# A change to a kernel

A Trainium2 kernel in raw Bass. Each change is traced through the code before it is run; then its result is given, and at the end why.

## The inputs

The reference program's inputs, by name, type and shape:

~~~text
L0_attn_x: float32 [2, 2048, 256]
L0_attn_Wqkv_w: float32 [768, 256]
L0_attn_Wqkv_b: float32 [768]
L0_attn_proj: float32 [24, 16]
L0_attn_out_w: float32 [256, 256]
L0_attn_out_b: float32 [256]
L0_ffn_cn_w1: float32 [256, 256]
L0_ffn_cn_b1: float32 [256]
L0_ffn_cn_w2: float32 [256, 128]
L0_ffn_cn_b2: float32 [128]
L0_ffn_cn_w3: float32 [128, 64]
L0_ffn_cn_b3: float32 [64]
L0_ffn_cn_w4: float32 [64, 1]
L0_ffn_cn_b4: float32 [1]
L0_ffn_gc_w1: float32 [256, 128]
L0_ffn_gc_b1: float32 [128]
L0_ffn_gc_w2: float32 [128, 64]
L0_ffn_gc_b2: float32 [64]
L0_ffn_gc_w3: float32 [64, 1]
L0_ffn_gc_b3: float32 [1]
L0_ffn_adaptive_range: float32 [1]
~~~

## The kernel

This version passes the check below. Parts that the changes do not touch are left out, as marked.

~~~python
from contextlib import ExitStack
from math import sqrt
import concourse.bass as bass
from concourse import mybir
ds = bass.ds
ALU = mybir.AluOpType
ACT = mybir.ActivationFunctionType
F32 = mybir.dt.float32
F16 = mybir.dt.float16
BF16 = mybir.dt.bfloat16
AX_X = mybir.AxisListType.X
P = 128
# ... lines 13 to 15 left out
D1, D2, D3 = 256, 128, 64
# ... lines 17 to 21 left out
HEADS, DH, FEAT = 16, 16, 24
STAGE_COLS = 4 * 512 + 8 * FEAT + 128 + 6
KEPT_COLS = 512 + 256 + 256
def macaron_kernel(nc, x_in, attn_rows, attn_kept_in, ffn_packed, out):
    BATCH, SEQ, DM = x_in.shape
    NBLK = BATCH * SEQ // P
    BLK_B = SEQ // P
    HALVES = DM // P
    TILE = 512
    TILES_B = SEQ // TILE
    BLK_T = TILE // P
    CYCLES = 3
    MCH = D1 // P
    assert HALVES == 2 and DM == 256 and D2 == P and D3 == 64 and SEQ % TILE == 0
    x_blocks = x_in.rearrange("b (n p) c -> p (b n) c", p=P)
    out_blocks = out.rearrange("b (n p) c -> p (b n) c", p=P)
    with ExitStack() as keep:
        def sb(name, shape, dt, scope=keep):
            return scope.enter_context(nc.sbuf_tensor(name, shape, dt))
        def psum(name, shape, scope, dt=F32):
            return scope.enter_context(nc.psum_tensor(name, shape, dt))
# ... lines 43 to 49 stand in the diff
        eps_col = sb("eps_col", [P, 1], F32)
        stats = sb("stats", [P, NBLK, 6], F32)
        packed = sb("packed", [P, PACKED_COLS], F32)
        def part(name):
            at, width = PACKED[name]
            return packed[:, at:at + width]
        w1 = part("w1").rearrange("p (k n) -> p k n", k=HALVES)
        w2 = part("w2").rearrange("p (k n) -> p k n", k=MCH)
# ... lines 58 to 66 left out
        x_loaded = [sem(f"x_loaded{i}", keep) for i in range(STEPS)]
        loaded = sem("loaded", keep)
        constants = sem("constants", keep)
# ... lines 70 to 75 left out
        def make_constants(pool):
            nc.gpsimd.memset(ident[:, :], 0.0).then_inc(constants, 1)
            nc.gpsimd.memset(twist_sign[:, :], 1.0).then_inc(constants, 1)
# ... lines 79 to 86 left out
        def ffn_weights(mark):
            mark(nc.vector.tensor_scalar(w1[:, 1, :], w1[:, 1, :], twist_sign[:, 0:1], None, ALU.mult))
            nc.vector.tensor_scalar(g1[:, 1, :], g1[:, 1, :], twist_sign[:, 0:1], None, ALU.mult)
            nc.vector.tensor_copy(w4_rep[:, :], w4.broadcast_to([P, P]))
            nc.vector.tensor_copy(g3_rep[:, :], g3.broadcast_to([D3, P]))
            nc.vector.tensor_scalar(b4_half[:, :], b4_half[:, :], 0.5, None, ALU.mult)
# ... lines 93 to 100 stand in the diff
            TILES = BATCH * TILES_B
            assert CYCLES == 3 and TILES_B == 4 and BATCH == 2 and MCH == HALVES == 2
            HALF = TILE // 2
# ... lines 104 to 106 left out
            assert sorted(order) == [(t, c) for t in range(TILES) for c in range(CYCLES)]
            units_at = {-1: [(0, 0), (1, 0)], 0: [(0, 1), (2, 0)], 1: [(1, 1), (3, 0)], 2: [(2, 1)], 3: [(3, 1)],
                        8: [(4, 0)], 9: [(4, 1)], 10: [(5, 0)], 11: [(5, 1)], 12: [(6, 0)], 13: [(6, 1)],
# ... lines 110 to 115 stand in the diff
            finished_at = {}
            for t in range(TILES_B):
                n = order.index((t, CYCLES - 1)) + 4
# ... lines 119 to 139 left out
            def slot(tile):
                return tile % TILES_B
            def source(blk):
                return x_tok[:, blk + (1 if first else 0), :]
# ... lines 144 to 150 stand in the diff
                c_times = sb(name + "_c_times", [P, MCH, TILE], F32, scope)
                act1 = sb(name + "_act1", [P, MCH, TILE], F32, scope)
                act2 = sb(name + "_act2", [P, TILE], F32, scope)
                act3 = sb(name + "_act3", [P, HALF], F32, scope)
                gate = sb(name + "_gate", [P, 2, TILE], F32, scope)
# ... lines 156 to 160 left out
                GAINS = TILES_B if last else 2
# ... lines 162 to 172 left out
                std = start["std"] if start else sb(name + "_std", [P, NBLK], F32, scope)
                rstd = start["rstd"] if start else sb(name + "_rstd", [P, NBLK], F32, scope)
                ps1 = psum(name + "_ps1", [P, MCH, TILE], scope)
                ps2 = psum(name + "_ps2", [P, TILE], scope)
                ps3 = psum(name + "_ps3", [P, TILE], scope)
                ps4 = psum(name + "_ps4", [P, 2, TILE], scope)
                ps_turn = psum(name + "_ps_turn", [P, 2, 2, DM], scope)
# ... lines 180 to 186 stand in the diff
                mean_parts = sem(name + "_mean_parts", scope)
                g_prod = sem(name + "_g_prod", scope)
                g_act = sem(name + "_g_act", scope)
                base_parts = sem(name + "_base_parts", scope)
                unit_done = sem(name + "_unit_done", scope)
                unit_kept = sem(name + "_unit_kept", scope)
                l2_done = sem(name + "_l2_done", scope)
                l3_done = sem(name + "_l3_done", scope)
                l4_done = sem(name + "_l4_done", scope)
                gelu1_done = sem(name + "_gelu1_done", scope)
                gelu2_done = sem(name + "_gelu2_done", scope)
                gelu3_done = sem(name + "_gelu3_done", scope)
                gate_done = sem(name + "_gate_done", scope)
                tok_done = sem(name + "_tok_done", scope)
                c_done = sem(name + "_c_done", scope)
                inner = sem(name + "_inner", scope)
                y_done = sem(name + "_y_done", scope)
                gains_done = sem(name + "_gains_done", scope)
                shift_done = sem(name + "_shift_done", scope)
                final_done = sem(name + "_final_done", scope)
                stored = [sem(f"{name}_stored{i}", scope) for i in range(2)] if last else None
                if first:
                    stage.update(yz=yz, y_next=y_next, ps1=ps1, ps2=ps2, ps3=ps3, ps4=ps4, ps_turn=ps_turn,
# ... lines 210 to 217 stand in the diff
                    return row.unsqueeze(1).broadcast_to([P, MCH, TILE])
                def quarters(rows):
                    return rows.rearrange("p (q c) -> p q c", q=4)
                with nc.Block() as block:
                    @block.tensor
                    def _(pe):
                        def fill(times, bank):
                            for _ in range(times):
                                nc.tensor.matmul(bank[:, 0:HALF], w1[:, 0, 0:P], w1[:, 0, :], start=True, stop=True)
                        def turn_normed(tile):
                            if tile >= STARTED:
# ... lines 229 to 235 stand in the diff
                                                                xn_tok(tile)[:, 2 * pair + j, h * P:(h + 1) * P],
                                                                ident[:, :])
                                m.then_inc(xn_turned, 1)
                        def global_layer(b, layer):
                            at = slice(b, b + 1)
                            bank = ps4[:, 1, HALF + 8:HALF + 9] if b == 0 else ps_turn[:, 0, 0, 0:1]
# ... lines 242 to 249 left out
                                                      stop=True) if layer == 1 else
                                     nc.tensor.matmul(bank, g3_rep[:, :], gact2[:, at], start=True,
                                                      stop=True))
# ... lines 253 to 267 stand in the diff
                            if j == 0:
                                pe.wait_ge(g_act, 3)
                            else:
# ... lines 271 to 290 left out
                        def second_layer(j):
                            for k in range(MCH):
                                pe.wait_ge(gelu1_done, MCH * j + k + 1)
                                if k == 0 and j > 0:
                                    pe.wait_ge(gelu2_done, j)
                                nc.tensor.matmul(ps2[:, :], w2[:, k, :], act1[:, k, :], start=(k == 0),
                                                 stop=(k == MCH - 1)).then_inc(l2_done, 1)
# ... lines 298 to 300 left out
                        if not start:
                            pe.wait_ge(w_ready, 1)
# ... lines 303 to 333 left out
                        if first:
                            stage["tensor"](pe)
                    @block.scalar
                    def _(act):
                        def keep_normed(tile):
                            for pair in range(2):
                                act.wait_ge(xn_turned, tile * 2 + pair + 1)
# ... lines 341 to 347 stand in the diff
                            at = slice(b, b + 1)
                            bank = ps4[:, 1, HALF + 8:HALF + 9] if b == 0 else ps_turn[:, 0, 0, 0:1]
                            act.wait_ge(g_prod, 3 * b + layer + 1)
# ... lines 351 to 357 left out
                        def deviations(part):
                            low, high = parts[part]
                            act.wait_ge(stats_done, 2 * high if first else high - (BLK_B if start else 0))
                            nc.scalar.activation(std[:, low:high], moments[:, low:high, 1], ACT.Sqrt,
                                                 bias=eps_col[:, 0:1]).then_inc(std_done, 1)
                        def keep_unit(tile, which):
                            u = unit_order.index((tile, which))
                            if tile >= TILES_B:
# ... lines 366 to 372 stand in the diff
                            if c == 0:
                                act.wait_ge(unit_kept, kept_count(tile, 0))
                            else:
                                act.wait_ge(y_done, y_count(tile, c - 1))
                            if n > 0:
                                act.wait_ge(l2_done, MCH * (n - 1) + m_ch + 1)
                            src = yz[:, slot(tile), 0, m_ch, :] if c == 0 else y_next[:, slot(tile), m_ch, :]
                            nc.scalar.activation(act1[:, m_ch, :], src, ACT.Gelu,
                                                 bias=b1[:, m_ch:m_ch + 1]).then_inc(gelu1_done, 1)
                        def gates(j):
                            tile, c = order[j]
                            act.wait_ge(l4_done, j + 1)
                            if c < CYCLES - 1:
# ... lines 386 to 388 left out
                                nc.scalar.activation(gate[:, i % 2, :].rearrange("p (h q) -> p h q", h=2), ps4[:, :, 0:HALF],
                                                     ACT.Tanh, bias=b4_half[:, 0:1], scale=0.5).then_inc(gate_done, 1)
                            nc.scalar.activation(t_tok[:, tile, c, :].rearrange("p (h i) -> p h i", h=2), ps4[:, :, HALF:HALF + 2],
                                                 ACT.Tanh, bias=b4_half[:, 0:1], scale=0.5).then_inc(tok_done, 1)
                        def shift(tile, blocks=range(BLK_T)):
# ... lines 394 to 396 left out
                            for i in blocks:
                                old, new = quarters(source(tile * BLK_T + i)), quarters(shifted[:, tile % SHIFTS, i, :])
                                for at, bias in ((slice(0, None, 3), 3), (slice(1, 3), 4)):
                                    nc.scalar.activation(new[:, at, :], old[:, at, :], ACT.Identity,
                                                         bias=gains[:, tile % GAINS, bias, i:i + 1],
                                                         scale=gains[:, tile % GAINS, 0, i:i + 1]).then_inc(shift_done, 1)
# ... lines 403 to 417 left out
                        for n in range(JOBS + 4):
# ... lines 419 to 436 left out
                            if 1 <= n < JOBS + 1:
                                j = n - 1
                                act.wait_ge(l2_done, MCH * (j + 1))
# ... lines 440 to 460 left out
                    if first:
                        @block.gpsimd
                        def _(pool):
                            make_constants(pool)
                            pool.wait_ge(xn_ready, TILES_B)
# ... lines 466 to 468 left out
                    def _(dve):
                        marks = [0]
                        def mark(ins):
                            marks[0] += 1
                            ins.then_inc(inner, 1)
                            return marks[0]
                        def statistics_of(low, high):
                            if first:
                                for blk in range(low, high):
                                    if blk % BLK_T == 0:
                                        dve.wait_ge(x_loaded[blk // BLK_T], 16)
                                    nc.vector.bn_stats(stats[:, blk, :], source(blk)).then_inc(stats_done, 1)
                                dve.wait_ge(stats_done, low + high)
                            for blk in range(low, high):
                                nc.vector.bn_aggr(moments[:, blk, :], stats[:, blk, :]).then_inc(stats_done, 1)
                        def deviations(part):
                            low, high = parts[part]
                            dve.wait_ge(std_done, part + (0 if start else 1))
                            nc.vector.reciprocal(rstd[:, low:high], std[:, low:high]).then_inc(rstd_done, 1)
                        def normalise(tile):
# ... lines 489 to 492 left out
                            for i in range(BLK_T):
                                blk = tile * BLK_T + i
# ... lines 495 to 502 stand in the diff
                                "p h (n two) -> p h n two", two=2)[:, :, :, 0]
                            nc.vector.tensor_reduce(mean[:, :, b:b + 1], sums, AX_X, ALU.add).then_inc(mean_parts, 1)
# ... lines 505 to 515 left out
                        def rotate(j):
# ... lines 517 to 520 left out
                            if marks[0]:
                                dve.wait_ge(inner, marks[0])
# ... lines 523 to 529 left out
                            dve.wait_ge(inner, moved)
                            if c == 0:
                                if tile in (2, 3):
                                    dve.wait_ge(xn_turned, 2 * TILES)
                                if tile >= TILES_B:
                                    dve.wait_ge(gelu1_done, MCH * (order.index((tile - TILES_B, 2)) + 1))
# ... lines 536 to 538 left out
                                dve.wait_ge(inner, moved)
                                mark(nc.vector.tensor_tensor(z, z, c_times[:, :, :], ALU.subtract))
                            else:
                                dve.wait_ge(gelu1_done, MCH * (order.index((tile, 1)) + 1))
                                nc.vector.tensor_tensor(new, new, c_times[:, :, :], ALU.add).then_inc(y_done, 1)
                        def first_couplings(j):
# ... lines 545 to 550 left out
                            if marks[0]:
                                dve.wait_ge(inner, marks[0])
# ... lines 553 to 555 left out
                            dve.wait_ge(inner, both)
                            product = mark(tt(kept, c_tok[:, 0, :], c_tok[:, 1, :], ALU.mult))
                            mark(tt(total, c_tok[:, 0, :], c_tok[:, 1, :], ALU.add))
                            dve.wait_ge(inner, product)
                            shares = mark(ts(kept, kept, -1.0, 1.0, ALU.mult, ALU.add))
                            dve.wait_ge(inner, shares)
                            scaled = mark(tt(out[:, 0:2, :], pair_tok[:, :, :],
                                             turn_tok[:, 0:1, :].broadcast_to([P, 2, BLK_T]), ALU.mult))
                            dve.wait_ge(inner, scaled)
                            moved = mark(tt(pair_tok[:, :, :], out[:, 0:2, :],
                                            moments[:, blks, 0:1].rearrange("p b a -> p a b").broadcast_to([P, 2, BLK_T]), ALU.mult))
                            dve.wait_ge(inner, moved)
                            mark(tt(out[:, 2, :], total, kept, ALU.subtract))
                            mark(tt(out[:, 3, :], total, kept, ALU.add))
                        def last_coupling(j):
# ... lines 571 to 575 left out
                            dve.wait_ge(inner, marks[0])
                            c3 = mark(ts(c_tok[:, 2, :], t_tok[:, tile, 2, :], gain[:, 0:1], base[:, b:b + 1], ALU.mult, ALU.add))
                            dve.wait_ge(inner, c3)
# ... lines 579 to 581 left out
                            dve.wait_ge(inner, third)
# ... lines 583 to 585 left out
                            dve.wait_ge(inner, beta_done)
                            ts(minus_beta, beta, -1.0, None, ALU.mult).then_inc(gains_done, 1)
                        def finish(tile, blocks=range(BLK_T)):
                            if last and tile >= 2:
                                dve.wait_ge(stored[tile % 2], 16 * (tile // 2))
                            for i in blocks:
                                blk = tile * BLK_T + i
                                dve.wait_ge(shift_done, 2 * blk + 2)
# ... lines 594 to 596 left out
                                for k, (at, other, factor) in enumerate(pieces if blk % 2 == 0 else pieces[::-1]):
                                    if 2 * blk + k > 1:
                                        dve.wait_ge(final_done, 2 * blk + k - 1)
# ... lines 600 to 602 left out
                        if first:
                            statistics_of(*parts[0])
                            statistics_of(*parts[1])
                            deviations(0)
                            normalise(0)
                            dve.wait_ge(loaded, 16)
# ... lines 609 to 631 stand in the diff
                        for n in range(2, JOBS + 4):
                            for tile in norm_at.get(n, []):
# ... lines 634 to 641 stand in the diff
                                    stage["aggregate"](dve, TILES_B - 1)
                                    stage["features_low"](dve)
                                first_couplings(order.index((tile, 1)))
                            if first and n == JOBS:
# ... lines 646 to 683 left out
                    if last:
                        @block.sync
                        def _(sp):
                            for k in range(TILES):
                                parts_of_tile = [range(0, BLK_T)] if k < TILES - 1 else [range(0, 2), range(2, BLK_T)]
                                for blocks in parts_of_tile:
                                    low, high = blocks[0], blocks[-1] + 1
                                    sp.wait_ge(final_done, 2 * (k * BLK_T + high))
                                    sp.dma_start(out_blocks[:, k * BLK_T + low:k * BLK_T + high, :],
                                                 finals[:, k % 2, low:high, :]).then_inc(stored[k % 2], 16)
                            sp.wait_ge(stored[0], 16 * TILES // 2)
                            sp.wait_ge(stored[1], 16 * (TILES // 2 + 1))
        STRIP = 32
# ... lines 697 to 700 left out
        X_SCALE = sqrt(SCALE)
        FSCALE = 4096.0
        UNSCALE = 1.0 / (FSCALE * FSCALE)
        WSCALE = 64.0
        LOCAL_SHARE = 1.0 - SCALE
        assert DH == 16 and FEAT == 24 and GROUPS == 4 and PER_G == 4
        def first_ffn_and_attention():
            with ExitStack() as scope:
                w_v = [sb(f"w_v_{part}", [P, HALVES, DM], F16, scope) for part in ("high", "low")]
                w_qf = [sb(f"w_qf_{part}", [P, HALVES, HEADS * FEAT], F16, scope) for part in ("high", "low")]
                attn_kept = sb("attn_kept", [P, KEPT_COLS], F32, scope)
# ... lines 712 to 719 stand in the diff
                log_k = nc.dram_tensor("log_k", (NBLK // BLK_T, P, GROUPS, TILE), F32, kind="Internal").ap()
                neg_kmax = sb("neg_kmax", [P, NBLK, GROUPS], F32, scope)
                g_base = sb("g_base", [P, NBLK, HEADS], F32, scope)
# ... lines 723 to 729 left out
                def projections(outer):
# ... lines 731 to 743 left out
                    w_q = [sb(f"w_q_{part}", [P, HALVES, DM], F16, outer) for part in ("high", "low")]
                    w_k = [sb(f"w_k_{part}", [P, HALVES, DM], F16, outer) for part in ("high", "low")]
# ... lines 746 to 765 left out
                    def S(name):
                        return sem("s_" + name, outer)
# ... lines 768 to 862 left out
                    def low_parts(pool):
                        for n in range(STAGES):
                            for ready, high, source, part in ((k_low_ready, k_high_ready, k32(n), 1), (q_low_ready, q_high_ready, q32(), 3)):
                                pool.wait_ge(high, n + 1)
                                if n >= 2:
                                    pool.wait_ge(split_stored[n % 2], 16 * 12 * (n // 2))
                                nc.gpsimd.tensor_tensor(split[:, n % 2, part, :, :], source, split[:, n % 2, part - 1, :, :],
                                                        ALU.subtract).then_inc(ready, 1)
# ... lines 871 to 877 left out
                                m = nc.tensor.matmul(stage["ps1"][:, k, i * HALF_HEADS * FEAT:(i + 1) * HALF_HEADS * FEAT],
                                                     wq_rows[:, i, k * P:(k + 1) * P], flat_proj, start=True, stop=True)
# ... lines 880 to 884 left out
                            m = nc.tensor.matmul(stage["ps1"][:, 0, i * HALF_HEADS * FEAT:(i + 1) * HALF_HEADS * FEAT],
                                                 bq_rep[:, i, :], flat_proj, start=True, stop=True)
                        m.then_inc(feat_product, 1)
                    def weights_high(act, i):
                        act.wait_ge(loaded, 32)
                        nc.scalar.activation((w_q, w_k, w_v)[i][0][:, :, :], wT[i], ACT.Copy, scale=SCALES[i]).then_inc(high_kept, 1)
                    def features_high(act):
                        for k in range(HALVES):
                            act.wait_ge(feat_product, k + 1)
                            nc.scalar.activation(w_qf[0][:, k, :], stage["ps1"][:, k, 0:HEADS * FEAT], ACT.Copy,
                                                 scale=X_SCALE * WSCALE).then_inc(high_kept, 1)
# ... lines 896 to 912 left out
                    def weights_low(dve, i):
                        pair = (w_q, w_k, w_v)[i]
                        dve.wait_ge(high_kept, i + 1)
                        nc.vector.scalar_tensor_tensor(pair[1][:, :, :], wT[i], SCALES[i], pair[0][:, :, :], ALU.mult, ALU.subtract)
                    def features_low(dve):
                        for k in range(HALVES):
                            dve.wait_ge(high_kept, 3 + k + 1)
                            low = nc.vector.scalar_tensor_tensor(w_qf[1][:, k, :], stage["ps1"][:, k, 0:HEADS * FEAT],
# ... lines 921 to 924 left out
                        nc.vector.tensor_scalar(b_qf[:, :], stage["ps1"][:, 0, 0:HEADS * FEAT], X_SCALE, None, ALU.mult)\
# ... lines 926 to 933 left out
                                    m = nc.tensor.transpose(stage["ps_turn"][:, pair, j, h * P:(h + 1) * P],
                                                            xn_tok(n)[:, 2 * pair + j, h * P:(h + 1) * P], ident[:, :])
# ... lines 936 to 958 left out
                                nc.tensor.matmul(stage["ps_turn"][:, 0, :, :].rearrange("p j c -> p (j c)"), w_k[0][:, 0, 0:P],
                                                 x_high[:, 0, 0:TILE], start=True, stop=True)
# ... lines 961 to 997 left out
                        nc.tensor.matmul(stage["ps1"][:, 0, 0:BATCH * HEADS], ones_sq[:, :],
                                         one_row[:, :, :, :].rearrange("p b g r -> p (b g r)"), start=True,
                                         stop=True).then_inc(spread, 1)
                        fill(11)
                    def deviations(act, part):
                        low, high = std_parts[part]
# ... lines 1004 to 1015 left out
                    def on_scalar(act, shift):
# ... lines 1017 to 1024 left out
                        def high(n, which):
# ... lines 1026 to 1050 left out
                    def aggregate(dve, tile):
                        for blk in range(tile * BLK_T, (tile + 1) * BLK_T):
                            nc.vector.bn_stats(stats[:, blk, :], x_tok[:, blk, :]).then_inc(stats_done, 1)
                        dve.wait_ge(stats_done, (tile + 1) * BLK_T)
                        for blk in range(tile * BLK_T, (tile + 1) * BLK_T):
                            nc.vector.bn_aggr(moments[:, blk, :], stats[:, blk, :]).then_inc(aggregated, 1)
                    def reciprocals(dve, part):
                        low, high = std_parts[part]
                        dve.wait_ge(std_done, part + 1)
                        nc.vector.reciprocal(rstd[:, low:high], std[:, low:high]).then_inc(rstd_done, 1)
                        dve.wait_ge(rstd_done, part + 1)
                    def normalise(dve, n):
# ... lines 1063 to 1066 left out
                        for j in range(BLK_T):
                            blk = n * BLK_T + j
# ... lines 1069 to 1071 left out
                    def x_lows(dve, n):
                        for pair in range(2):
                            dve.wait_ge(x_high_ready, 2 * n + pair + 1)
                            at = (n * BLK_T + 2 * pair) * P
                            nc.vector.tensor_tensor(x_low[:, :, at:at + 2 * P].rearrange("p h (j c) -> p h j c", j=2),
                                                    stage["ps_turn"][:, pair, :, :].rearrange("p j (h c) -> p h j c", h=HALVES),
                                                    x_high[:, :, at:at + 2 * P].rearrange("p h (j c) -> p h j c", j=2),
                                                    ALU.subtract).then_inc(x_low_ready, 1)
# ... lines 1080 to 1152 left out
                def attention_blocks(outer, start):
# ... lines 1154 to 1177 left out
                    with ExitStack() as scope:
                        q_parts = [sb(f"q_{part}", [P, 3, GROUPS, P], F16, scope) for part in ("high", "low")]
# ... lines 1180 to 1193 left out
                        qf_parts = [sb(f"qf_{part}", [P, 2, GROUPS, P], F16, scope) for part in ("high", "low")]
# ... lines 1195 to 1201 left out
                        state = sb("kv_state", [P, GROUPS, STRIP], F32, scope)
# ... lines 1203 to 1212 left out
                        pairs = [psum(f"pair{i}", [P, 2, 512], scope) for i in range(3)]
                        ps_local = psum("ps_local", [P, GROUPS * P], scope)
                        ps_global = psum("ps_global", [P, GROUPS * P], scope)
                        Q_PAIR, K_PAIR, F_PAIR = (0, 0, 2, 2), (1, 1, 0, 0), (2, 2, 1, 1)
                        SUM_PAIR, VALUE_PAIR, OUT_PAIR, TURN_PAIR, MAX_PAIR = 0, 2, 0, 1, 2
                        PASSES = ((0, x_high), (1, x_high), (0, x_low))
# ... lines 1219 to 1226 stand in the diff
                        qf_exp_ready, qf_pad_ready = S("qf_exp_ready"), S("qf_pad_ready")
                        log_loaded = S("log_loaded")
                        kf_exp_ready, kf32_ready, kf_high_ready, kf_low_ready = S("kf_exp_ready"), S("kf32_ready"), S("kf_high_ready"), S("kf_low_ready")
                        turned, qf32_ready, kf_tok_ready = S("turned"), S("qf32_ready"), S("kf_tok_ready")
                        qf_high_ready, qf_low_ready = S("qf_high_ready"), S("qf_low_ready")
                        qs_product, qs_max = S("qs_product"), S("qs_max")
                        lift_arg_ready, lift_exp_ready = S("lift_arg_ready"), S("lift_exp_ready")
# ... lines 1234 to 1240 left out
                        r_ready, ctx_parts, ctx_ready = S("r_ready"), S("ctx_parts"), S("ctx_ready")
# ... lines 1242 to 1248 left out
                        def row_of(n):
                            return x_tok[:, n:n + 1, :].rearrange("p a c -> p (a c)")
                        with nc.Block() as block:
                            @block.gpsimd
                            def _(pool):
                                def low_key_features(n):
# ... lines 1255 to 1258 left out
                                    nc.gpsimd.tensor_tensor(kf_low[:, n % RING, :, :], kf32[:, :, :],
                                                            kf_high[:, n % RING, :, :], ALU.subtract).then_inc(kf_low_ready, 1)
                                def shift_features(n):
                                    pool.wait_ge(qf_max_ready, n + 1)
                                    nc.gpsimd.tensor_tensor(qf_tok[:, :, :], qf_tok[:, :, :],
                                                            qf_max[:, :].unsqueeze(2).broadcast_to([P, HEADS, FEAT]),
                                                            ALU.subtract).then_inc(qf_shifted, 1)
                                def low_features(n):
                                    pool.wait_ge(qf_high_ready, n + 1)
                                    wait(pool, f_product, GROUPS * (n - 1))
                                    nc.gpsimd.tensor_tensor(qf_low[:, n % 2, :, :], qf32[:, n % 2, :, :],
                                                            qf_high[:, n % 2, :, :], ALU.subtract).then_inc(qf_low_ready, 1)
                                def output_bias(n):
                                    nc.gpsimd.tensor_tensor(row_of(n), row_of(n), b_o[:, :], ALU.add).then_inc(x_biased, 1)
# ... lines 1273 to 1284 left out
                            def _(sp):
# ... lines 1286 to 1309 left out
                                sp.wait_ge(log_loaded, 16 * NBLK)
# ... lines 1311 to 1594 left out
                            def _(act):
# ... lines 1596 to 1620 left out
                                def turned_features(n):
# ... lines 1622 to 1628 left out
                                    nc.scalar.activation(kf_tok[:, n % 3, :], dst[:, 1, :], ACT.Copy).then_inc(kf_tok_ready, 1)
# ... lines 1630 to 1650 left out
                                def place_maxima(n):
                                    act.wait_ge(max_turned, n + 1)
                                    wait(act, max_placed, 16 * n)
                                    nc.scalar.activation(max_rows[:, :], pairs[MAX_PAIR][:, 1, :].bitcast(BF16)[0:HEADS, 0:P],
                                                         ACT.Copy).then_inc(max_rows_ready, 1)
# ... lines 1656 to 1660 left out
                                def keep_sums(n):
                                    act.wait_ge(local_done, 2 * (n + 1))
                                    wait(act, sums_turned, n)
                                    nc.scalar.activation(sums[:, 0, :], ps_local[:, :], ACT.Copy).then_inc(local_kept, 1)
                                    act.wait_ge(global_done, 2 * (n + 1))
                                    nc.scalar.activation(sums[:, 1, :], ps_global[:, :], ACT.Copy).then_inc(global_kept, 1)
# ... lines 1667 to 1693 left out
                                act.wait_ge(next_counted, 1)
                                nc.scalar.activation(start["std"][:, 0:BLK_B], start["moments"][:, 0:BLK_B, 1], ACT.Sqrt,
                                                     bias=eps_col[:, 0:1]).then_inc(next_std, 1)
                                context_turned(LAST, TURN_PAIR)
                            @block.vector
                            def _(dve):
# ... lines 1700 to 1773 left out
                                def normalise(n, pair):
# ... lines 1775 to 1801 left out
                                    nc.vector.tensor_tensor(ctx[:, :], flat(ctx_a[:, :, :]), ctx[:, :], ALU.add)\
                                        .then_inc(ctx_ready, 1)
                                def add_output(n, pair):
                                    dve.wait_ge(y_product, n + 1)
                                    dve.wait_ge(x_biased, n + 1)
# ... lines 1807 to 1817 stand in the diff
                                    dve.wait_ge(next_rstd, 1)
                                    for tile in range(2):
                                        rows = start["y_next"][:, 2 + tile, :, :].rearrange("p m (i c) -> p (m i) c", c=DM)
                                        for i in range(BLK_T):
                                            blk = tile * BLK_T + i
                                            nc.vector.tensor_scalar(rows[:, i, :], x_tok[:, blk, :], start["moments"][:, blk, 0:1],
# ... lines 1824 to 1830 stand in the diff
                                    if now:
                                        maximum(s, 0)
                                        values(s)
# ... lines 1834 to 1923 left out
~~~

## The check

Each version is built for the chip and then run in the instruction-level simulator with its race detector on. The run must end, and the outputs must be finite and agree with the reference within bounds. A version can fail by a data race, a semaphore race, a deadlock, NaN or inf, wrong values, a read of memory that it has not written, or a refusal by the build. The simulator fills memory that was never written with NaN and refuses most reads of bytes that still belong to an earlier tile.

## Change 1, to the kernel above

~~~diff
--- before.py
+++ after.py
@@ -43,7 +43,10 @@
         def sem(name, scope):
             return scope.enter_context(nc.semaphore(name))
         x_tok = sb("x_tok", [P, NBLK + 1, DM], F32)
-        xn_ch = sb("xn_ch", [P, HALVES, NBLK * P], F32)
+        x_parts = sb("x_parts", [P, HALVES, 2 * NBLK * P], F16)
+        x_high, x_low = x_parts[:, :, 0:NBLK * P], x_parts[:, :, NBLK * P:2 * NBLK * P]
+        W1_SCALE = 64.0
+        w1_parts = sb("w1_parts", [P, 3, 2, D1], F16)
         ident = sb("ident", [P, P], F32)
         twist_sign = sb("twist_sign", [P, 1], F32)
         ones_col = sb("ones_col", [P, 1], F32)
@@ -93,8 +96,7 @@
             nc.vector.tensor_scalar(gb3_half[:, :], gb3_half[:, :], 0.5, None, ALU.mult)
             mark(nc.vector.tensor_scalar(gain[:, :], rng[:, :], 0.3, None, ALU.mult))
         def starting_arrays(scope):
-            return dict(w1_neg=sb("ffn2_w1_neg", [P, D1], F32, scope),
-                        y_next=sb("ffn2_y_next", [P, TILES_B, MCH, TILE], F32, scope),
+            return dict(y_next=sb("ffn2_y_next", [P, TILES_B, MCH, TILE], F32, scope),
                         moments=sb("ffn2_moments", [P, NBLK, 2], F32, scope),
                         std=sb("ffn2_std", [P, NBLK], F32, scope), rstd=sb("ffn2_rstd", [P, NBLK], F32, scope))
         def ffn(name, first, last, stage=None, start=None):
@@ -110,6 +112,7 @@
                         14: [(7, 0)], 15: [(7, 1)]}
             unit_order = [u for n in sorted(units_at) for u in units_at[n]]
             norm_at = {2: [4], 3: [5, 6], 4: [7]}
+            lows_at = {3: ((4,), (5, 6)), 5: ((7,), ())}
             GLOBAL_STEPS = ((0, 1, 2), (7, 8, 9))
             STD_STEP = 1
             WEIGHT_STEPS = (5, 6, 7)
@@ -144,7 +147,6 @@
             with ExitStack() as scope:
                 STARTED = 2 if start else 0
                 start = start or {}
-                w1_neg = start["w1_neg"] if start else sb(name + "_w1_neg", [P, D1], F32, scope)
                 yz = sb(name + "_yz", [P, TILES_B, 2, MCH, TILE], F32, scope)
                 y_next = start["y_next"] if start else sb(name + "_y_next", [P, TILES_B, MCH, TILE], F32, scope)
                 c_now = sb(name + "_c_now", [P, TILE], F32, scope)
@@ -180,7 +182,8 @@
                 stats_done = sem(name + "_stats_done", scope)
                 std_done = sem(name + "_std_done", scope)
                 rstd_done = sem(name + "_rstd_done", scope)
-                w_ready = sem(name + "_w_ready", scope)
+                w_ready = sem(name + "_w_ready", scope) if first else None
+                xn_low_kept = sem(name + "_xn_low_kept", scope)
                 xn_ready = sem(name + "_xn_ready", scope)
                 xn_turned = sem(name + "_xn_turned", scope)
                 xn_kept = sem(name + "_xn_kept", scope)
@@ -210,8 +213,8 @@
                                  units=MCH * len(unit_order), unit_done=unit_done, unit_kept=unit_kept, jobs=JOBS,
                                  tok_done=tok_done, gate_done=gate_done, gates=len(rotated), g_act=g_act,
                                  gelu1_done=gelu1_done, gelus=MCH * JOBS)
-                def state(h, tile):
-                    return xn_ch[:, h, tile * TILE:(tile + 1) * TILE]
+                def state(part, h, tile):
+                    return (x_high, x_low)[part][:, h, tile * TILE:(tile + 1) * TILE]
                 def xn_tok(tile):
                     return y_next[:, 2 + tile % 2, :, :].rearrange("p m (i c) -> p (m i) c", c=DM)
                 def wide(row):
@@ -229,7 +232,7 @@
                                 pe.wait_ge(xn_ready, tile + 1 - STARTED)
                             for pair in range(2):
                                 if tile > 0:
-                                    pe.wait_ge(xn_kept, 4 * (tile - 1) + 2 * pair + 2)
+                                    pe.wait_ge(xn_low_kept, 4 * (tile - 1) + 2 * pair + 2)
                                 for j in range(2):
                                     for h in range(HALVES):
                                         m = nc.tensor.transpose(ps_turn[:, pair, j, h * P:(h + 1) * P],
@@ -253,15 +256,17 @@
                             m.then_inc(g_prod, 1)
                         def unit(tile, which):
                             u = unit_order.index((tile, which))
-                            terms = ([(w1[:, 0, :], 0), (w1[:, 1, :], 1)] if which == 0
-                                     else [(w1[:, 0, :], 1), (w1_neg[:, :], 0)])
+                            terms = ((0, 0), (1, 1)) if which == 0 else ((0, 1), (2, 0))
+                            passes = [(w, 0, h, part) for w, h in terms for part in (0, 1)] + [(w, 1, h, 0) for w, h in terms]
                             pe.wait_ge(xn_kept, 4 * (tile + 1))
                             for m_ch in range(MCH):
                                 if u > 0:
                                     pe.wait_ge(unit_kept, MCH * (u - 1) + m_ch + 1)
-                                for i, (w, h) in enumerate(terms):
-                                    m = nc.tensor.matmul(ps1[:, m_ch, :], w[:, m_ch * P:(m_ch + 1) * P],
-                                                         state(h, tile), start=(i == 0), stop=(i == 1))
+                                for i, (w, x_part, h, w_part) in enumerate(passes):
+                                    if i == 4 and m_ch == 0:
+                                        pe.wait_ge(xn_low_kept, 4 * (tile + 1))
+                                    m = nc.tensor.matmul(ps1[:, m_ch, :], w1_parts[:, w, w_part, m_ch * P:(m_ch + 1) * P],
+                                                         state(x_part, h, tile), start=(i == 0), stop=(i == 5))
                                 m.then_inc(unit_done, 1)
                         def gate_product(j):
                             pe.wait_ge(gelu3_done, j + 1)
@@ -341,7 +346,7 @@
                                 blk = tile * BLK_T + 2 * pair
                                 for h, scale in ((0, ones_col), (1, twist_sign)):
                                     nc.scalar.activation(
-                                        xn_ch[:, h, blk * P:(blk + 2) * P].rearrange("p (j c) -> p j c", j=2),
+                                        x_high[:, h, blk * P:(blk + 2) * P].rearrange("p (j c) -> p j c", j=2),
                                         ps_turn[:, pair, :, h * P:(h + 1) * P], ACT.Identity, scale=scale[:, 0:1],
                                         accum_out=block_sums[:, h, blk:blk + 1]).then_inc(xn_kept, 1)
                         def global_activation(b, layer):
@@ -366,7 +371,8 @@
                                 act.wait_ge(y_done, y_count(tile - TILES_B, 1))
                             for m_ch in range(MCH):
                                 act.wait_ge(unit_done, MCH * u + m_ch + 1)
-                                nc.scalar.activation(yz[:, slot(tile), which, m_ch, :], ps1[:, m_ch, :], ACT.Copy)\
+                                nc.scalar.activation(yz[:, slot(tile), which, m_ch, :], ps1[:, m_ch, :], ACT.Copy,
+                                                     scale=1.0 / W1_SCALE)\
                                     .then_inc(unit_kept, 1)
                         def first_gelu(n, m_ch):
                             tile, c = order[n]
@@ -495,8 +501,24 @@
                                 t = nc.vector.tensor_scalar(xn_tok(tile)[:, i, :], source(blk), moments[:, blk, 0:1],
                                                             rstd[:, blk:blk + 1], ALU.subtract, ALU.mult)
                             t.then_inc(xn_ready, 1)
-                        def negate_weights():
-                            nc.vector.tensor_scalar(w1_neg[:, :], w1[:, 1, :], -1.0, None, ALU.mult).then_inc(w_ready, 1)
+                        def split_weights():
+                            high = mark(nc.vector.tensor_scalar(w1_parts[:, 0:2, 0, :], w1, W1_SCALE, None, ALU.mult))
+                            dve.wait_ge(inner, high)
+                            low = mark(nc.vector.scalar_tensor_tensor(w1_parts[:, 0:2, 1, :], w1, W1_SCALE, w1_parts[:, 0:2, 0, :],
+                                                                      ALU.mult, ALU.subtract))
+                            dve.wait_ge(inner, low)
+                            nc.vector.tensor_scalar(w1_parts[:, 2, :, :], w1_parts[:, 1, :, :], -1.0, None, ALU.mult)\
+                                .then_inc(w_ready, 1)
+                        def low_normed(tile):
+                            for pair in range(2):
+                                blk = tile * BLK_T + 2 * pair
+                                for h, scale in ((0, ones_col), (1, twist_sign)):
+                                    at = (slice(None), h, slice(blk * P, (blk + 2) * P))
+                                    dve.wait_ge(xn_kept, 4 * tile + 2 * pair + h + 1)
+                                    nc.vector.scalar_tensor_tensor(
+                                        x_low[at].rearrange("p (j c) -> p j c", j=2), ps_turn[:, pair, :, h * P:(h + 1) * P],
+                                        scale[:, 0:1], x_high[at].rearrange("p (j c) -> p j c", j=2), ALU.mult, ALU.subtract)\
+                                        .then_inc(xn_low_kept, 1)
                         def mean_of(b):
                             dve.wait_ge(xn_kept, 4 * TILES_B * (b + 1))
                             sums = block_sums[:, :, b * BLK_B:(b + 1) * BLK_B].rearrange(
@@ -609,23 +631,30 @@
                             dve.wait_ge(constants, 3)
                             ffn_weights(mark)
                             dve.wait_ge(inner, marks[0])
-                            negate_weights()
+                            split_weights()
                             statistics_of(*parts[2])
                             deviations(1)
                             normalise(1)
+                            low_normed(0)
                             statistics_of(*parts[3])
                             deviations(2)
                             normalise(2)
+                            low_normed(1)
                             deviations(3)
                             normalise(3)
+                            low_normed(2)
                             low, high = parts[4]
                             statistics_of(low, low + 2 * BLK_T)
+                            low_normed(3)
                             mean_of(0)
                             statistics_of(low + 2 * BLK_T, high)
                         else:
                             for tile in range(STARTED, TILES_B):
                                 normalise(tile)
+                                low_normed(tile - STARTED)
                             statistics_of(*parts[1])
+                            for tile in range(TILES_B - STARTED, TILES_B):
+                                low_normed(tile)
                             mean_of(0)
                         base_of(0)
                         deviations(len(parts) - 1)
@@ -634,8 +663,12 @@
                                 normalise(tile)
                             if n == GLOBAL_STEPS[1][0] - 1:
                                 mean_of(1)
+                            for tile in lows_at.get(n, ((), ()))[0]:
+                                low_normed(tile)
                             if 3 <= n < JOBS + 3 and order[n - 3][1] < CYCLES - 1:
                                 rotate(n - 3)
+                            for tile in lows_at.get(n, ((), ()))[1]:
+                                low_normed(tile)
                             for tile in couplings_at.get(n, []):
                                 if first and tile == TILES_B:
                                     dve.wait_ge(final_done, 2 * BLK_T * TILES_B)
@@ -712,8 +745,6 @@
                 w_o = attn_kept[:, 0:HALVES * DM].rearrange("p (k n) -> p k n", k=HALVES)
                 b_v, b_o = attn_kept[:, 2 * DM:3 * DM], attn_kept[:, 3 * DM:4 * DM]
                 b_qf = sb("b_qf", [P, HEADS * FEAT], F32, scope)
-                x_parts = xn_ch[:, :, :].bitcast(F16)
-                x_high, x_low = x_parts[:, :, 0:NBLK * P], x_parts[:, :, NBLK * P:2 * NBLK * P]
                 STRIPS = (NBLK // BLK_T, PER_G, 2, DH, 2, HALVES, TILE)
                 k_dram = nc.dram_tensor("k_strips", STRIPS, F16, kind="Internal").ap()
                 q_dram = [nc.dram_tensor(f"q_strips_{part}", STRIPS, F16, kind="Internal").ap() for part in ("high", "low")]
@@ -1219,8 +1250,7 @@
                         def S(name):
                             return sem("a_" + name, scope)
                         cleared = S("cleared")
-                        rows_counted, next_counted = S("rows_counted"), S("next_counted")
-                        next_std, next_rstd = S("next_std"), S("next_rstd")
+                        next_counted, next_std, next_rstd = S("next_counted"), S("next_std"), S("next_rstd")
                         qk_loaded = [S(f"qk_loaded{i}") for i in range(3)]
                         vq_product, v_ready, qf_ready = S("vq_product"), S("v_ready"), S("qf_ready")
                         qf_max_ready, qf_shifted, g_scale_ready = S("qf_max_ready"), S("qf_shifted"), S("g_scale_ready")
@@ -1807,11 +1837,10 @@
                                     nc.vector.tensor_tensor(row_of(n), pairs[pair][:, 1, 0:DM], row_of(n), ALU.add)\
                                         .then_inc(y_ready, 1)
                                 def next_moments():
-                                    dve.wait_ge(rows_counted, BLK_B)
+                                    dve.wait_ge(ctx_ready, BLK_B + 1)
                                     for blk in range(BLK_B):
                                         a = nc.vector.bn_aggr(start["moments"][:, blk, :], stats[:, blk, :])
                                     a.then_inc(next_counted, 1)
-                                    nc.vector.tensor_scalar(start["w1_neg"][:, :], w1[:, 1, :], -1.0, None, ALU.mult)
                                 def next_rows():
                                     dve.wait_ge(next_std, 1)
                                     nc.vector.reciprocal(start["rstd"][:, 0:BLK_B], start["std"][:, 0:BLK_B]).then_inc(next_rstd, 1)
@@ -1824,7 +1853,7 @@
                                                                     start["rstd"][:, blk:blk + 1], ALU.subtract, ALU.mult)
                                 def statistics(n):
                                     dve.wait_ge(y_ready, n + 1)
-                                    nc.vector.bn_stats(stats[:, n, :], row_of(n)).then_inc(rows_counted, 1)
+                                    nc.vector.bn_stats(stats[:, n, :], row_of(n))
                                 dve.wait_ge(cleared, 3)
                                 for s in range(NBLK + 1):
                                     now, before, older = s <= LAST, s - 1, s - 2
~~~

### Trace

1. The diff, in order.
 - `xn_ch` F32 becomes `x_parts` F16 with views `x_high` and `x_low`; `w1_parts` [P,3,2,256] F16 is new, and `w1_neg` goes.
 - `lows_at` is new. `w_ready` exists only in the first FFN. `xn_low_kept` is new.
 - `state` takes a part. `turn_normed` waits on `xn_low_kept`. `unit` runs six fp16 passes into `ps1`.
 - `keep_normed` writes `x_high`, and `keep_unit` scales by 1/64.
 - `split_weights` and `low_normed` are added to the Vector queue, with calls before and inside the job loop.
 - Attention drops its bitcast views and `rows_counted`. `next_moments` waits for `ctx_ready` 17, and `statistics` no longer increments.

2. Storage. The old array is 2*4096*4 = 32768 bytes per partition. The new one is 2*8192*2 = 32768. `w1_parts` adds 3*2*256*2 = 3072 and each `w1_neg` frees 1024. Growth is about 2 KiB; the total cannot be formed from the printed allocations.

3. Weights. `ffn_weights(mark)` and `dve.wait_ge(inner, marks[0])` precede `split_weights()`, so the twisted `w1[:, 1, :]` has landed. High is fp16(64*w). After a wait on `high`, low is `w1*64 - high`. After a wait on `low`, row 2 becomes minus row 1 for both parts. The slices are [P,2,256] against [P,2,256], and [P,2,256] for the negation. PE waits `w_ready` under `if not start`, which the first FFN takes. The second FFN has `start` and never touches the `None`; its `w1_parts` lives in `keep` and is already written. Closed.

4. Does the product mean the same? For which=1, terms are ((0,1),(2,0)). Passes as (w, x_part, h, w_part) are (0,0,1,0), (0,0,1,1), (2,0,0,0), (2,0,0,1), (0,1,1,0), (2,1,0,0). That is w0*x1 - w1*x0, missing only low times low. Start is i=0 and stop is i=5, in one bank per `m_ch` (512 fp32). `scale=1.0 / W1_SCALE` removes the 64. With high and low fp16 parts, the remaining relative error is near 2^-22. `accum_out` stays in fp32: the Trainium skill's page "ScalarE activation tables" says the accumulator adds fp32 results, so `block_sums` does not pick up fp16 rounding. Values hold.

5. Are parts complete before reads? `unit(0)` waits `xn_kept` 4 before the high passes and `xn_low_kept` 4 before i=4. Tile 7 waits 32 and 32. `low_normed` makes 2*2 increments per tile in tile order, so 4*(tile+1) is exact. Its operand `x_high[at]` is guarded by `xn_kept >= 4*tile + 2*pair + h + 1`; for tile 0 these are 1, 2, 3, 4. Only ACT increments that semaphore, in the same h order.

6. Reuse of `ps_turn`. Each pair is 2*256*4 = 2048 bytes, one bank. `turn_normed(1)` waits `xn_low_kept` 2 and 4, and each low part itself waited for the ACT read, so both readers are finished. The b=1 global bank `ps_turn[:, 0, 0, 0:1]` depends on `mean_parts`. `mean_of(1)` is at n=6, after `low_normed(7)` at n=5 on the same Vector queue. Closed.

7. Can ACT and Vector be in one bank together? After `xn_kept` 1, Vector may read pair 0, h=0, while ACT still reads pair 0, h=1: the same bank and partitions, different columns. The skill's "PSUM — Partial Sum Buffer" page counts read against read of one bank and quadrant by two engines as a collision. Nothing orders these two reads. No byte conflicts, since both only read `ps_turn`, and their outputs differ. By contrast `x_lows` waits for a whole pair. This stays an exposed point on silicon; whether the race detector reports two reads is not settled by the code.

8. Deadlock in the first FFN? `low_normed(0)` needs PE turn(0) and ACT keep(0). `normalise(0)` is already issued. Turn(1) needs low(0); turn(2) needs low(1), which comes after `normalise(2)`; `normalise(2)` itself needs at most tile 0's slot. Turn(3) needs low(2), issued before low(3) waits. ACT's opening order is left out; a keep(0) placed behind `deviations(3)` would stall, yet nothing printed puts it there.

9. Job loop. At n=2 `normalise(4)` is issued. At n=3 `normalise(5)` and `normalise(6)` need slots of tiles 3 and 4, both turned without low(4). Then low(4) frees turn(5), `rotate(0)` follows, and low(5), low(6) free turn(6), turn(7). At n=4 `normalise(7)` needs tile 5's slot. At n=5 low(7) comes before `rotate(2)`. `rotate` for tiles 2 and 3 waits `xn_turned` 16, whose prerequisite low(6) is already queued at n=3. The PE and ACT steps are left out; no printed cycle appears.

10. Second FFN. With STARTED=2: `normalise(2)`, low(0), `normalise(3)`, low(1), statistics, low(2), low(3). `normalise(3)` needs turn(1), which needs low(0): already issued. `mean_of(0)` follows. Closed.

11. Attention overwriting `x_parts`. The byte mapping changes: `x_low` of attention tile 0 used to cover the first half of FFN tile 4's state, and now covers only low tile 0. The stage passes `unit_done` with the full unit count; the waits themselves are left out. A completed unit implies both parts were written and read, so a full-count wait covers all accesses.

12. `next_moments`. It reads `stats[:, 0:16]` written on Vector. The old wait was 16 `bn_stats` completions. The new one is the 17th `ctx_ready`, a Vector increment. The Vector engine is strict FIFO by the skill, but a read after write needs a semaphore, and this wait is one only if `statistics(15)` precedes the 17th context sum. In the loop with `older = s - 2` that placement is left out. Dropping `then_inc` leaves no printed waiter on `rows_counted`; the names removed from `S(...)` have no printed use.

13. Weighing. Values, counts and operand shapes close on printed lines. The riskiest new access is the Vector read of `ps_turn` in `low_normed`, closed for data by `dve.wait_ge(xn_kept, 4 * tile + 2 * pair + h + 1)` and for reuse by PE's `xn_low_kept` wait; the read-read bank overlap of step 7 and the `ctx_ready` placement of step 12 are the remaining doubts. The forecast is a pass, with a race as the main alternative.

Verdict before the run: it passes the check (chance of passing: 64 in 100).

### Result

The version failed with a data race.

~~~text
PsumBankConflict: PSUM bank conflict (core 0): DVE READ(ffn1_ps_turn) and the earlier Activation READ(ffn1_ps_turn) both use PSUM bank 6, partitions 0-31, and nothing orders them: the earlier instruction is Activation instruction #4 and engine DVE is only synchronized with Activation instructions through #3.
Prior Instruction I-1369 : ACT Activation out=[dt.float16@x_parts_set+8192:[[16384, 128], [1, 256]], dt.float32@ffn1_block_sums_set+32:[[64, 128], [1, 1]]] in=[dt.float32@ffn1_ps_turn_set+128:[[1024, 128], [256, 2], [1, 128]], 0, dt.float32@twist_sign_set:[[1, 128], [1, 1]], 0] func=ActivationFunctionType.Identity  update:S[ffn1_xn_kept]++1
Current Instruction I-2411 : DVE TensorScalarPtr wait:S[ffn1_xn_kept]>=1 out=[dt.float16@x_parts_set+4096:[[16384, 128], [1, 256]]] in=[dt.float32@ffn1_ps_turn_set:[[1024, 128], [256, 2], [1, 128]], dt.float32@ones_col_set:[[1, 128], [1, 1]], dt.float16@x_parts_set:[[16384, 128], [1, 256]]] op0=AluOpType.mult reverse0=False op1=AluOpType.subtract reverse1=False apply_transpose=False is_tensor_scalar_addr=False is_scalar_tensor_tensor=True is_tensor_tensor_scan=False negate_second_output=False  update:S[ffn1_xn_low_kept]++1
~~~

## Trying a fix

Step 7 found it: DVE waits `S[ffn1_xn_kept]>=1`, covering Activation instruction through #3, while #4 reads `ffn1_ps_turn` in bank 6. The h = 0 wait must count both reads of its pair, hence + 2; no other printed wait has this slip.

~~~diff
--- before.py
+++ after.py
@@ -515,5 +515,5 @@
                                 for h, scale in ((0, ones_col), (1, twist_sign)):
                                     at = (slice(None), h, slice(blk * P, (blk + 2) * P))
-                                    dve.wait_ge(xn_kept, 4 * tile + 2 * pair + h + 1)
+                                    dve.wait_ge(xn_kept, 4 * tile + 2 * pair + 2)
                                     nc.vector.scalar_tensor_tensor(
                                         x_low[at].rearrange("p (j c) -> p j c", j=2), ps_turn[:, pair, :, h * P:(h + 1) * P],
~~~

Both ACT reads of a pair now precede either Vector read. ACT's next reads use the other pair's bank, and the same bank is rewritten only after `xn_low_kept`. The new count needs no later transpose, so no cycle is added, and storage is unchanged. A fault hidden so far, in the left-out order of steps or the `ctx_ready` wait of `next_moments`, remains the main risk. Chance of passing: 77 in 100.

The patched version passed the check.

The run confirms that the pair-wide count orders the two engines' reads of the bank; the patched version was not run on a chip. The patch cures the fault. It gives up only the overlap of Vector's h = 0 read with ScalarE's h = 1 read of the same pair, which was the conflict. The wait stays inside the h loop, so its second pass repeats a count already met. No printed line shows another place to mend.

## Why change 1 failed

The rule that decides the case comes from the message and from the Trainium skill's page "PSUM — Partial Sum Buffer": two engines may not be in one bank and quadrant at once, reads against reads and disjoint columns included.

Before the change, the printed lines had ScalarE alone reading the transposes that `turn_normed` puts in `ps_turn`, so its two reads of a pair followed each other in one queue. Vector's `x_lows` reads that tensor too, but in the attention's stage and after `x_high_ready` has counted the pair.

A chip would be harmed if the reads overlap: by that page it raises `PSUM_COLLISION` (status 1004), and colliding readers mostly get wrong data.

The trace in hindsight. Step 7 found the exact pair and cited the page, then dropped it: "whether the race detector reports two reads is not settled by the code". The check fails a version for a data race, the result files this PSUM bank conflict as one, and the page counts reads against reads, so the unordered pair should have decided the verdict.

Step 13 then called the read closed "for data" and ranked a certain missing order as a doubt. Step 5 checked the same counts only for `x_high`, not for the bank.

Step 9's finding of no printed cycle stands: `normalise(5)` reuses tile 3's slot and `normalise(6)` reuses tile 4's. The `ctx_ready` wait that step 12 doubted is unchanged in the patched version, whose run ended without a report.

To carry over. When a second engine is made to read a PSUM tile that another engine evacuates in several instructions, check that every instruction of that engine on the bank and quadrant is ordered before or after the new read, not only the one that produced its operand; two reads of different columns still conflict.
